# A change to a kernel

A Trainium2 kernel in raw Bass. Each change is traced through the code before it is run; then its result is given, and at the end why.

## The inputs

From the reference program:

~~~python
kernel_name = 'mk_dlrm_tower_d1_rec_r8_3a2b06'
~~~

The reference program's inputs, by name, type and shape:

~~~text
r_dense_features: float32 [512, 128]
ids: int32 [512, 26]
tbl_0: float32 [1000, 128]
tbl_1: float32 [12500, 128]
tbl_2: float32 [1250, 128]
tbl_3: float32 [1000, 128]
tbl_4: float32 [12500, 128]
tbl_5: float32 [1250, 128]
tbl_6: float32 [1000, 128]
tbl_7: float32 [125000, 128]
tbl_8: float32 [12500, 128]
tbl_9: float32 [1250, 128]
tbl_10: float32 [1250, 128]
tbl_11: float32 [1250, 128]
tbl_12: float32 [1250, 128]
tbl_13: float32 [12500, 128]
tbl_14: float32 [1250, 128]
tbl_15: float32 [1250, 128]
tbl_16: float32 [12500, 128]
tbl_17: float32 [12500, 128]
tbl_18: float32 [1000, 128]
tbl_19: float32 [1250, 128]
tbl_20: float32 [12500, 128]
tbl_21: float32 [1000, 128]
tbl_22: float32 [1250, 128]
tbl_23: float32 [12500, 128]
tbl_24: float32 [1000, 128]
tbl_25: float32 [1250, 128]
W_top1: float32 [607, 512]
b_top1: float32 [512]
W_top2: float32 [512, 256]
b_top2: float32 [256]
W_top3: float32 [256, 1]
~~~

## The kernel

This version passes the check below.

~~~python
import numpy as np
import concourse.bass as bass
from concourse import mybir
from contextlib import ExitStack
FP32 = mybir.dt.float32
FP32R = mybir.dt.float32r
BF16 = mybir.dt.bfloat16
INT32 = mybir.dt.int32
UINT32 = mybir.dt.uint32
ACT = mybir.ActivationFunctionType
ALU = mybir.AluOpType
P = 128
B = 512
D = 128
TABLE_ROWS = [1000, 12500, 1250, 1000, 12500, 1250, 1000, 125000, 12500, 1250, 1250, 1250, 1250,
              12500, 1250, 1250, 12500, 12500, 1000, 1250, 12500, 1000, 1250, 12500, 1000, 1250]
TABLES = len(TABLE_ROWS)
N = TABLES + 1
NPAD = 32
H1, H2 = 512, 256
F1, F2 = H1 // P, H2 // P
PAIRS = N * (N - 1) // 2
TILES = B // P
QUADS = P // NPAD
LOOKUP_FROM = [0, 0, 0, 0, 0, 0, 1, 1, 2]
LOOKUPS = len(LOOKUP_FROM)
EARLY_LOOKUPS = LOOKUP_FROM.count(0)
BY_SIZE = sorted(range(TABLES), key=lambda f: TABLE_ROWS[f])
LOOKED_UP = BY_SIZE[:LOOKUPS]
GATHERED = sorted(BY_SIZE[LOOKUPS:])
SLOT_FEATURES = [f + 1 for f in LOOKED_UP] + [0] + [f + 1 for f in GATHERED]
DENSE_SLOT = LOOKUPS
FILL = 4
HALF = (N - 1) // 2
VECS = HALF + 1
VEC_SLOTS = -(-VECS // QUADS)
def gathered_slots(tile):
    return range(sum(first <= tile for first in LOOKUP_FROM), N)
def turn_fills(tile):
    slots = gathered_slots(tile)
    n = -(-len(slots) // FILL)
    return [range(max(slots.start, N - FILL * (n - k)), N - FILL * (n - k - 1)) for k in range(n)]
GATHERS = [(tile, slot) for tile in range(TILES) for slot in gathered_slots(tile) if slot != DENSE_SLOT]
GROUPS = P // QUADS
BANK = 512
GRAM_BANKS = 3
TURN_BANKS = 3
ROUND_GROUPS = 16
ROUNDS = GROUPS // ROUND_GROUPS
CHUNKS = [-(-TABLE_ROWS[f] // P) for f in LOOKED_UP]
CHUNKS_MAX = max(CHUNKS)
CHUNK_BASE = [sum(CHUNKS[:u]) for u in range(LOOKUPS + 1)]
TABLE_BUFS = 3
ONEHOT_MAX = max(n * (B - first * P) for n, first in zip(CHUNKS, LOOKUP_FROM))
WARM_UPS = 18
KEEP_WARM = 4
ACT_QUADS = 1
ACT_CHUNKS = 1
def dve_chunks(u):
    n = CHUNKS[u] - ACT_CHUNKS
    return [range(0, n // 2), range(n // 2, n)]
def chunk_rows(u, c):
    full = CHUNKS[u] - 1
    return P if c < full else TABLE_ROWS[LOOKED_UP[u]] - full * P
def chunk_row_ids():
    p = np.arange(P)
    columns = [p * (CHUNKS[u] - 1) + c if c < CHUNKS[u] - 1 else p + P * c
               for u in range(LOOKUPS) for c in range(CHUNKS[u])]
    return np.stack(columns, axis=1).astype(np.float32)
def pair_row(a, b):
    a, b = min(a, b), max(a, b)
    return D + a * N - a * (a + 1) // 2 + (b - a - 1)
def interaction_rows():
    rows = np.full((P, VEC_SLOTS), D + PAIRS + D)
    for t in range(VECS):
        for m in range(N):
            n = t if t < HALF and t < m <= t + HALF else t + HALF
            if m != n and m != t and (t < HALF or m < HALF):
                rows[(t % QUADS) * NPAD + m, t // QUADS] = pair_row(SLOT_FEATURES[n], SLOT_FEATURES[m])
    return rows
def schedule():
    steps = []
    def prepare(u):
        if u < LOOKUPS:
            steps.append(("prepare", u))
    def lookup(u):
        if u < LOOKUPS:
            steps.append(("lookup", u))
    def turns(tile, first, last):
        steps.extend(("turn", tile, k) for k in range(len(turn_fills(tile)))[first:last])
    def warm():
        steps.append(("warm", sum(kind == "gram" for kind, *_ in steps)))
    early = EARLY_LOOKUPS
    prepare(0)
    prepare(1)
    for k in range(max(early, len(turn_fills(0)))):
        if k < early:
            lookup(k)
            if k + 2 < early:
                prepare(k + 2)
        turns(0, k, k + 1)
        if k == early - 2:
            prepare(early)
    warm()
    steps.append(("gram", 0, 0))
    turns(1, 0, 1)
    steps.append(("gram", 0, 1))
    turns(1, 1, 2)
    steps.append(("last_place", 0))
    prepare(early + 1)
    lookup(early)
    turns(1, 2, 4)
    lookup(early + 1)
    turns(1, 4, None)
    prepare(early + 2)
    for tile in range(1, TILES - 1):
        warm()
        steps.append(("gram", tile, 0))
        turns(tile + 1, 0, 1)
        steps += [("layer1", tile - 1), ("relu1", tile - 1)]
        turns(tile + 1, 1, 2)
        steps += [("gram", tile, 1), ("last_place", tile), ("layer2", tile - 1)]
        if tile == 1:
            lookup(early + 2)
        turns(tile + 1, 2, 3)
        steps.append(("relu2", tile - 1))
        if tile == TILES - 2:
            steps += [("layer1", tile), ("relu1", tile)]
        turns(tile + 1, 3, None)
        steps += [("layer3", tile - 1), ("copy_y", tile - 1)]
    tile = TILES - 1
    warm()
    steps += [("gram", tile, 0), ("gram", tile, 1), ("layer2", tile - 1), ("last_place", tile),
              ("relu2", tile - 1), ("layer1", tile), ("relu1", tile), ("layer3", tile - 1), ("copy_y", tile - 1),
              ("layer2", tile), ("relu2", tile), ("layer3", tile), ("copy_y", tile)]
    return steps
def dlrm_tower(nc, dense, ids, lookup_ids, row_ids, tables, w1_pairs, w1_dense, w2, w3, b1, b2,
               ident, low_mask, out):
    ctx = ExitStack()
    with ctx:
        def sb(name, shape, dt=FP32):
            return ctx.enter_context(nc.sbuf_tensor(name, shape, dt))
        def pb(name, shape):
            return ctx.enter_context(nc.psum_tensor(name, shape, FP32))
        def sem(name):
            return ctx.enter_context(nc.semaphore(name))
        ids_sb = sb("ids_sb", [P, TILES, TABLES], INT32)
        dense_sb = sb("dense_sb", [P, TILES, D])
        rows_sb = sb("rows_sb", [P, len(GATHERS), D])
        table_sb = sb("table_sb", [P, TABLE_BUFS, CHUNKS_MAX, D])
        lookup_ids_sb = sb("lookup_ids_sb", [P, TABLE_BUFS, B], INT32)
        high_sb = sb("high_sb", [P, 2, CHUNKS_MAX, D], FP32R)
        low_sb = sb("low_sb", [P, 2, CHUNKS_MAX, D], FP32R)
        row_ids_sb = sb("row_ids_sb", [P, CHUNK_BASE[LOOKUPS]])
        onehot_sb = sb("onehot_sb", [P, 2, ONEHOT_MAX], FP32R)
        zeros_sb = sb("zeros_sb", [P, BANK], BF16)
        ident_sb = sb("ident_sb", [P, P])
        mask_sb = sb("mask_sb", [P, HALF], INT32)
        w1p_sb = sb("w1p_sb", [P, VEC_SLOTS, H1])
        w1d_sb = sb("w1d_sb", [P, 2, H1])
        w2_sb = sb("w2_sb", [P, F1, H2])
        w3_sb = sb("w3_sb", [P, F2])
        b1_sb = sb("b1_sb", [P, F1])
        b2_sb = sb("b2_sb", [P, F2])
        feats = sb("feats", [P, B, NPAD])
        vecs = sb("vecs", [P, 2, VECS, GROUPS])
        pairs = sb("pairs", [P, VEC_SLOTS, 2, P])
        h1_sb = sb("h1_sb", [P, F1, P])
        h2_sb = sb("h2_sb", [P, F2, P])
        y_sb = table_sb[0:1, 0, 0:B // D, :].rearrange("p c d -> p (c d)")
        turn_ps = [pb(f"turn_ps{i}", [P, FILL, P]) for i in range(TURN_BANKS)]
        gram_ps = [pb(f"gram_ps{i}", [P, BANK]) for i in range(GRAM_BANKS)]
        h1_ps = pb("h1_ps", [P, F1, P])
        tail_ps = pb("tail_ps", [P, BANK])
        h2_ps = tail_ps[:, 0:H2].rearrange("p (f b) -> p f b", f=F2)
        y_ps = tail_ps[0:1, H2:H2 + P]
        def h1_bank(tile, f):
            return turn_ps[0][:, 0, :] if (tile, f) == (TILES - 1, F1 - 1) else h1_ps[:, f, :]
        def h2_bank(tile, c):
            return turn_ps[1][:, 0, :] if (tile, c) == (TILES - 1, F2 - 1) else h2_ps[:, c, :]
        ids_loaded = sem("ids_loaded")
        ident_loaded = sem("ident_loaded")
        dense_loaded = sem("dense_loaded")
        mask_loaded = sem("mask_loaded")
        row_ids_loaded = sem("row_ids_loaded")
        lookup_ids_loaded = [sem(f"lookup_ids_loaded{u}") for u in range(LOOKUPS)]
        table_loaded = [[sem(f"table_loaded{u}_{part}") for part in range(2)] for u in range(LOOKUPS)]
        w1p_loaded = sem("w1p_loaded")
        w1d_loaded = sem("w1d_loaded")
        w2_loaded = sem("w2_loaded")
        small_loaded = sem("small_loaded")
        rows_gathered = [[sem(f"rows_gathered{t}_{k}") for k in range(len(turn_fills(t)))]
                         for t in range(TILES)]
        high_split = sem("high_split")
        low_split = sem("low_split")
        distance_made = sem("distance_made")
        onehot_dve = sem("onehot_dve")
        onehot_act = sem("onehot_act")
        chunk_used = sem("chunk_used")
        slots_zeroed = sem("slots_zeroed")
        zeros_made = sem("zeros_made")
        w1d_summed = sem("w1d_summed")
        turned = sem("turned")
        copied_act = sem("copied_act")
        copied_dve = sem("copied_dve")
        gram_done = sem("gram_done")
        high_taken = sem("high_taken")
        low_taken = sem("low_taken")
        placed_act = sem("placed_act")
        placed_dve = sem("placed_dve")
        h1_done = sem("h1_done")
        h1_relu = sem("h1_relu")
        h2_done = sem("h2_done")
        h2_relu = sem("h2_relu")
        y_done = sem("y_done")
        y_copied = sem("y_copied")
        y_stored = sem("y_stored")
        def onehots(u, chunks):
            rows = B - LOOKUP_FROM[u] * P
            at = onehot_sb[:, u % 2, chunks[0] * rows:(chunks[-1] + 1) * rows]
            return at.rearrange("p (c b) -> p c b", b=rows)
        steps = schedule()
        fills = [step for step in steps if step[0] in ("lookup", "turn")]
        def copier(step):
            if step[0] == "lookup" or step[1] == 0:
                return "act"
            return "act" if step[2] % 2 else "dve"
        copied = {"act": copied_act, "dve": copied_dve}
        def copies(i, engine):
            return sum(copier(step) == engine for step in fills[:i])
        def wait_copied(engine, i):
            for name, copied_by in copied.items():
                if copies(i, name):
                    engine.wait_ge(copied_by, copies(i, name))
        def run(own):
            for kind, *args in steps:
                if kind in own:
                    own[kind](*args)
        def wait_filled(engine, i):
            if fills[i][0] == "lookup":
                engine.wait_ge(chunk_used, CHUNK_BASE[fills[i][1] + 1])
            else:
                engine.wait_ge(turned, sum(kind == "turn" for kind, *_ in fills[:i + 1]))
        block = ctx.enter_context(nc.Block())
        @block.sync
        def _(sp):
            def load_lookup(u):
                at, table, full = u % TABLE_BUFS, tables[LOOKED_UP[u]], CHUNKS[u] - 1
                if u >= TABLE_BUFS:
                    sp.wait_ge(onehot_act, ACT_CHUNKS * (u - TABLE_BUFS + 1))
                    sp.wait_ge(onehot_dve, 2 * (u - TABLE_BUFS + 1))
                    sp.wait_ge(low_split, 2 * (u - TABLE_BUFS + 1))
                sp.dma_start(lookup_ids_sb[:, at, :], lookup_ids[u:u + 1, :].to_broadcast([P, B])).then_inc(
                    lookup_ids_loaded[u], 16)
                by_chunk = table[0:full * P, :].rearrange("(p c) d -> p c d", c=full)
                for part, c in enumerate(dve_chunks(u)):
                    sp.dma_start(table_sb[:, at, c.start:c.stop, :],
                                 by_chunk[:, c.start:c.stop, :]).then_inc(table_loaded[u][part], 16)
                sp.dma_start(table_sb[0:chunk_rows(u, full), at, full, :],
                             table[full * P:, :]).then_inc(table_loaded[u][1], 16)
            sp.dma_start(ids_sb[:, :, :], ids).then_inc(ids_loaded, 16)
            sp.dma_start(row_ids_sb[:, :], row_ids).then_inc(row_ids_loaded, 16)
            load_lookup(0)
            sp.dma_start(ident_sb[:, :], ident).then_inc(ident_loaded, 16)
            sp.dma_start(dense_sb[:, :, :], dense).then_inc(dense_loaded, 16)
            for u in range(1, TABLE_BUFS):
                load_lookup(u)
            sp.dma_start(mask_sb[:, :], low_mask).then_inc(mask_loaded, 16)
            sp.dma_start(w1d_sb[:, :, :], w1_dense).then_inc(w1d_loaded, 16)
            sp.dma_start(b1_sb[:, :], b1).then_inc(small_loaded, 16)
            sp.dma_start(b2_sb[:, :], b2).then_inc(small_loaded, 16)
            sp.dma_start(w3_sb[:, :], w3).then_inc(small_loaded, 16)
            for u in range(TABLE_BUFS, LOOKUPS):
                load_lookup(u)
            sp.dma_start(w1p_sb[:, :, :], w1_pairs).then_inc(w1p_loaded, 16)
            sp.dma_start(w2_sb[:, :, :], w2).then_inc(w2_loaded, 16)
            sp.wait_ge(y_copied, TILES)
            sp.dma_start(out, y_sb[:, :]).then_inc(y_stored, 16)
            sp.wait_ge(y_stored, 16)
        @block.gpsimd
        def _(pool):
            pool.wait_ge(ids_loaded, 16)
            for tile in range(TILES):
                for k, slots in enumerate(turn_fills(tile)):
                    for slot in slots:
                        if slot != DENSE_SLOT:
                            f = SLOT_FEATURES[slot] - 1
                            pool.indirect_dma_start(
                                out=rows_sb[:, GATHERS.index((tile, slot)), :], out_offset=None, in_=tables[f],
                                in_offset=bass.IndirectOffsetOnAxis(
                                    ids_sb[:, tile, f:f + 1].bitcast(UINT32), 0),
                            ).then_inc(rows_gathered[tile][k], 16)
        @block.tensor
        def _(pe):
            def next_bank(step):
                i = fills.index(step)
                if i >= TURN_BANKS:
                    engine = copier(fills[i - TURN_BANKS])
                    pe.wait_ge(copied[engine], copies(i - TURN_BANKS + 1, engine))
                return turn_ps[i % TURN_BANKS]
            def turn(tile, k):
                bank, slots = next_bank(("turn", tile, k)), turn_fills(tile)[k]
                if tile == 0 and k == 0:
                    pe.wait_ge(ident_loaded, 16)
                    pe.wait_ge(dense_loaded, 16)
                if gathers := sum(slot != DENSE_SLOT for slot in slots):
                    pe.wait_ge(rows_gathered[tile][k], 16 * gathers)
                for n, slot in enumerate(slots):
                    rows = dense_sb[:, tile, :] if slot == DENSE_SLOT else rows_sb[:, GATHERS.index((tile, slot)), :]
                    last = nc.tensor.transpose(bank[:, n, :], rows, ident_sb[:, :])
                last.then_inc(turned, 1)
            def lookup(u):
                cols = slice(LOOKUP_FROM[u] * P, B)
                bank = next_bank(("lookup", u))[:, :, :].rearrange("p n b -> p (n b)")[:, cols]
                for c in range(CHUNKS[u]):
                    for part, chunks in enumerate(dve_chunks(u)):
                        if c == chunks[0]:
                            pe.wait_ge(high_split, 2 * u + part + 1)
                            pe.wait_ge(low_split, 2 * u + part + 1)
                            pe.wait_ge(onehot_dve, 2 * u + part + 1)
                    if c >= CHUNKS[u] - ACT_CHUNKS:
                        pe.wait_ge(onehot_act, ACT_CHUNKS * (u + 1) - (CHUNKS[u] - 1 - c))
                    rows = chunk_rows(u, c)
                    picked = onehots(u, [c])[0:rows, 0, :]
                    nc.tensor.matmul(bank, high_sb[0:rows, u % 2, c, :], picked, start=c == 0, stop=False)
                    nc.tensor.matmul(bank, low_sb[0:rows, u % 2, c, :], picked,
                                     start=False, stop=c == CHUNKS[u] - 1).then_inc(chunk_used, 1)
            def gram_round(tile, r):
                i = tile * ROUNDS + r
                if i == 0:
                    pe.wait_ge(slots_zeroed, 1)
                if r == 0:
                    needed = [("lookup", u) for u in range(LOOKUPS) if LOOKUP_FROM[u] <= tile]
                    needed += [("turn", tile, k) for k in range(len(turn_fills(tile)))]
                    wait_copied(pe, 1 + max(fills.index(step) for step in needed))
                if i >= GRAM_BANKS:
                    pe.wait_ge(low_taken, i - GRAM_BANKS + 1)
                for n in range(ROUND_GROUPS):
                    for q in range(QUADS):
                        b = tile * P + q * GROUPS + r * ROUND_GROUPS + n
                        last = nc.tensor.matmul(
                            gram_ps[i % GRAM_BANKS][q * NPAD:(q + 1) * NPAD, n * N:(n + 1) * N],
                            feats[:, b, :], feats[:, b, 0:N], start=True, stop=True)
                last.then_inc(gram_done, 1)
            def layer1(tile):
                cols = slice(tile * P, (tile + 1) * P)
                if tile == 0:
                    pe.wait_ge(w1p_loaded, 16)
                    pe.wait_ge(w1d_summed, 1)
                else:
                    pe.wait_ge(h1_relu, F1 * tile)
                pe.wait_ge(placed_dve, (tile + 1) * ROUNDS)
                pe.wait_ge(placed_act, (tile + 1) * ROUNDS)
                for f in range(F1):
                    fs = slice(f * P, (f + 1) * P)
                    nc.tensor.matmul(h1_bank(tile, f), w1d_sb[:, 0, fs], feats[:, cols, DENSE_SLOT],
                                     start=True, stop=False)
                    for s in range(VEC_SLOTS):
                        k = min(QUADS, VECS - s * QUADS) * NPAD
                        last = nc.tensor.matmul(h1_bank(tile, f), w1p_sb[0:k, s, fs], pairs[0:k, s, tile % 2, :],
                                                start=False, stop=s == VEC_SLOTS - 1)
                    if f >= F1 - 2:
                        last.then_inc(h1_done, 1)
            def layer2(tile):
                if tile == 0:
                    pe.wait_ge(w2_loaded, 16)
                else:
                    pe.wait_ge(h2_relu, F2 * tile)
                    pe.wait_ge(y_copied, tile)
                for c in range(F2):
                    for f in range(F1):
                        if c == 0:
                            pe.wait_ge(h1_relu, F1 * tile + f + 1)
                        last = nc.tensor.matmul(h2_bank(tile, c), w2_sb[:, f, c * P:(c + 1) * P], h1_sb[:, f, :],
                                                start=f == 0, stop=f == F1 - 1)
                    last.then_inc(h2_done, 1)
            def layer3(tile):
                if tile == 0:
                    pe.wait_ge(small_loaded, 48)
                for c in range(F2):
                    pe.wait_ge(h2_relu, F2 * tile + (c + 1 if tile == TILES - 1 else F2))
                    last = nc.tensor.matmul(y_ps, w3_sb[:, c:c + 1], h2_sb[:, c, :],
                                            start=c == 0, stop=c == F2 - 1)
                last.then_inc(y_done, 1)
            def warm(rounds):
                if rounds >= GRAM_BANKS:
                    pe.wait_ge(low_taken, rounds - GRAM_BANKS + 1)
                for _ in range(KEEP_WARM):
                    nc.tensor.matmul(gram_ps[rounds % GRAM_BANKS][:, :], zeros_sb[:, 0:P], zeros_sb[:, :],
                                     start=True, stop=True)
            pe.wait_ge(zeros_made, 1)
            for _ in range(WARM_UPS):
                nc.tensor.matmul(gram_ps[0][:, :], zeros_sb[:, 0:P], zeros_sb[:, :], start=True, stop=True)
            run({"lookup": lookup, "turn": turn, "gram": gram_round, "warm": warm,
                 "layer1": layer1, "layer2": layer2, "layer3": layer3})
        def copy_fill(copy, i):
            kind, which, *k = fills[i]
            if kind == "lookup":
                cols = slice(LOOKUP_FROM[which] * P, B)
                return copy(feats[:, cols, which], turn_ps[i % TURN_BANKS][:, :, :].rearrange("p n b -> p (n b)")[:, cols])
            slots = turn_fills(which)[k[0]]
            return copy(feats[:, which * P:(which + 1) * P, slots.start:slots.stop].rearrange("p b n -> p n b"),
                        turn_ps[i % TURN_BANKS][:, 0:len(slots), :])
        def gram_columns(tile, r, first, count):
            at = gram_ps[(tile * ROUNDS + r) % GRAM_BANKS][:, 0:ROUND_GROUPS * N].rearrange("p (g c) -> p g c", c=N)
            return at[:, :, first:first + count]
        def vec_places(tile, r, last):
            return vecs[:, tile % 2, 0:last, r * ROUND_GROUPS:(r + 1) * ROUND_GROUPS].rearrange("p t g -> p g t")
        def place(engine, copy, placed, tile, r, quads):
            engine.wait_ge(low_taken, tile * ROUNDS + r + 1)
            if r == 0 and tile >= 2:
                engine.wait_ge(h1_done, 2 * (tile - 1))
            first, end = r * ROUND_GROUPS, (r + 1) * ROUND_GROUPS
            for to in quads:
                slots = len(range(to, VECS, QUADS))
                for q in range(QUADS):
                    b = q * GROUPS
                    last = copy(pairs[to * NPAD:(to + 1) * NPAD, 0:slots, tile % 2, b + first:b + end],
                                vecs[q * NPAD:(q + 1) * NPAD, tile % 2, to:VECS:QUADS, first:end])
            last.then_inc(placed, 1)
        @block.scalar
        def _(act):
            def copy_out(*step):
                if copier(step) == "act":
                    i = fills.index(step)
                    wait_filled(act, i)
                    copy_fill(nc.scalar.copy, i).then_inc(copied_act, 1)
            def prepare(u):
                at, full, rest = u % TABLE_BUFS, CHUNKS[u] - 1, chunk_rows(u, CHUNKS[u] - 1)
                cols = slice(LOOKUP_FROM[u] * P, B)
                if u >= 2:
                    act.wait_ge(chunk_used, CHUNK_BASE[u - 1])
                for part, c in enumerate(dve_chunks(u)):
                    act.wait_ge(table_loaded[u][part], 16 * (part + 1))
                    last = nc.scalar.copy(high_sb[:, u % 2, c.start:c.stop, :], table_sb[:, at, c.start:c.stop, :])
                    if part == 1:
                        last = nc.scalar.copy(high_sb[0:rest, u % 2, full, :], table_sb[0:rest, at, full, :])
                    last.then_inc(high_split, 1)
                if u == 0:
                    act.wait_ge(row_ids_loaded, 16)
                act.wait_ge(lookup_ids_loaded[u], 16)
                chunks = range(CHUNKS[u] - ACT_CHUNKS, CHUNKS[u])
                for c in chunks:
                    row = CHUNK_BASE[u] + c
                    nc.scalar.activation(onehots(u, [c])[:, 0, :], lookup_ids_sb[:, at, cols], ACT.Abs,
                                         bias=row_ids_sb[:, row:row + 1], scale=-1.0).then_inc(distance_made, 1)
                for s, c in enumerate(chunks):
                    act.wait_ge(distance_made, u * ACT_CHUNKS + s + 1)
                    picked = onehots(u, [c])[:, 0, :]
                    nc.scalar.activation(picked, picked.bitcast(FP32), ACT.Relu,
                                         bias=1.0, scale=-1.0).then_inc(onehot_act, 1)
            def take_high(tile, r):
                i = tile * ROUNDS + r
                act.wait_ge(gram_done, i + 1)
                if r == 0 and tile >= 2:
                    act.wait_ge(placed_dve, (tile - 1) * ROUNDS)
                nc.scalar.copy(vec_places(tile, r, VECS), gram_columns(tile, r, HALF, VECS)).then_inc(high_taken, 1)
                if r > 0:
                    place_part(tile, r - 1)
            def place_part(tile, r):
                place(act, nc.scalar.copy, placed_act, tile, r, range(QUADS - ACT_QUADS, QUADS))
            def copy_y(tile):
                act.wait_ge(y_done, tile + 1)
                if tile == 0:
                    act.wait_ge(low_split, 2 * LOOKUPS)
                nc.scalar.copy(y_sb[:, tile * P:(tile + 1) * P], y_ps).then_inc(y_copied, 1)
            run({"prepare": prepare, "lookup": lambda u: copy_out("lookup", u),
                 "turn": lambda tile, k: copy_out("turn", tile, k), "gram": take_high,
                 "last_place": lambda tile: place_part(tile, ROUNDS - 1), "copy_y": copy_y})
        @block.vector
        def _(dve):
            def copy_out(*step):
                if copier(step) == "dve":
                    i = fills.index(step)
                    wait_filled(dve, i)
                    copy_fill(nc.vector.tensor_copy, i).then_inc(copied_dve, 1)
            def prepare(u):
                at, full, rest = u % TABLE_BUFS, CHUNKS[u] - 1, chunk_rows(u, CHUNKS[u] - 1)
                cols = slice(LOOKUP_FROM[u] * P, B)
                if u >= 2:
                    dve.wait_ge(chunk_used, CHUNK_BASE[u - 1])
                dve.wait_ge(lookup_ids_loaded[u], 16)
                for part, chunks in enumerate(dve_chunks(u)):
                    for c in chunks:
                        row = CHUNK_BASE[u] + c
                        last = nc.vector.tensor_scalar(onehots(u, [c])[:, 0, :], lookup_ids_sb[:, at, cols],
                                                       row_ids_sb[:, row:row + 1], None, ALU.is_equal)
                    last.then_inc(onehot_dve, 1)
                    dve.wait_ge(high_split, 2 * u + part + 1)
                    first, end = chunks.start, chunks.stop
                    last = nc.vector.tensor_tensor(low_sb[:, u % 2, first:end, :], table_sb[:, at, first:end, :],
                                                   high_sb[:, u % 2, first:end, :].bitcast(FP32), ALU.subtract)
                    if part == 1:
                        last = nc.vector.tensor_tensor(low_sb[0:rest, u % 2, full, :], table_sb[0:rest, at, full, :],
                                                       high_sb[0:rest, u % 2, full, :].bitcast(FP32), ALU.subtract)
                    last.then_inc(low_split, 1)
            def take_low(tile, r):
                i = tile * ROUNDS + r
                if i == 0:
                    dve.wait_ge(w1d_loaded, 16)
                    nc.vector.tensor_tensor(w1d_sb[:, 0, :], w1d_sb[:, 0, :], w1d_sb[:, 1, :],
                                            ALU.add).then_inc(w1d_summed, 1)
                    dve.wait_ge(mask_loaded, 16)
                dve.wait_ge(high_taken, i + 1)
                where = mask_sb[:, :].unsqueeze(1).to_broadcast([P, ROUND_GROUPS, HALF])
                nc.vector.copy_predicated(vec_places(tile, r, HALF), where,
                                          gram_columns(tile, r, 0, HALF)).then_inc(low_taken, 1)
                place(dve, nc.vector.tensor_copy, placed_dve, tile, r, range(QUADS - ACT_QUADS))
            def relu1(tile):
                if tile == 0:
                    dve.wait_ge(small_loaded, 48)
                else:
                    dve.wait_ge(h2_done, F2 * tile)
                for f in range(F1):
                    if f == 0:
                        dve.wait_ge(h1_done, 2 * tile + (1 if tile == TILES - 1 else 2))
                    elif f == F1 - 1:
                        dve.wait_ge(h1_done, 2 * tile + 2)
                    nc.vector.tensor_scalar(h1_sb[:, f, :], h1_bank(tile, f), b1_sb[:, f:f + 1], 0.0,
                                            ALU.add, ALU.max).then_inc(h1_relu, 1)
            def relu2(tile):
                if tile > 0:
                    dve.wait_ge(y_done, tile)
                for c in range(F2):
                    dve.wait_ge(h2_done, F2 * tile + (c + 1 if tile == TILES - 1 else F2))
                    nc.vector.tensor_scalar(h2_sb[:, c, :], h2_bank(tile, c), b2_sb[:, c:c + 1], 0.0,
                                            ALU.add, ALU.max).then_inc(h2_relu, 1)
            nc.vector.memset(zeros_sb[:, :], 0.0).then_inc(zeros_made, 1)
            nc.vector.memset(feats[:, :, N:NPAD], 0.0).then_inc(slots_zeroed, 1)
            dve.wait_ge(row_ids_loaded, 16)
            run({"prepare": prepare, "lookup": lambda u: copy_out("lookup", u),
                 "turn": lambda tile, k: copy_out("turn", tile, k), "gram": take_low,
                 "relu1": relu1, "relu2": relu2})
def kernel(**inputs):
    import concourse.bacc as bacc
    from concourse.bass_utils import run_bass_kernel_spmd
    host = {name: np.asarray(a) for name, a in inputs.items()}
    w1 = host["W_top1"]
    w1_padded = np.concatenate([w1, np.zeros((1, H1), w1.dtype)])
    m = np.arange(P)[:, None] % NPAD
    t = np.arange(HALF)[None, :]
    split = lambda a, parts: np.ascontiguousarray(a.reshape(parts, P, -1).transpose(1, 0, 2))
    arrays = {
        "dense": split(host["r_dense_features"], TILES),
        "ids": split(host["ids"], TILES),
        "lookup_ids": np.ascontiguousarray(host["ids"][:, LOOKED_UP].T),
        "row_ids": chunk_row_ids(),
        "w1_pairs": w1_padded[interaction_rows()],
        "w1_dense": np.ascontiguousarray(np.stack([w1[:D], w1[D + PAIRS:]], axis=1)),
        "w2": split(host["W_top2"], F1),
        "w3": np.ascontiguousarray(host["W_top3"].reshape(F2, P).T),
        "b1": np.ascontiguousarray(host["b_top1"].reshape(F1, P).T),
        "b2": np.ascontiguousarray(host["b_top2"].reshape(F2, P).T),
        "ident": np.eye(P, dtype=np.float32),
        "low_mask": ((m > t) & (m <= t + HALF)).astype(np.int32),
    }
    for f in range(TABLES):
        arrays[f"tbl_{f}"] = np.ascontiguousarray(host[f"tbl_{f}"])
    nc = bacc.Bacc("TRN2", target_bir_lowering=False, num_devices=1)
    aps = {name: nc.dram_tensor(f"in_{name}", a.shape, mybir.dt.from_np(a.dtype), kind="ExternalInput").ap()
           for name, a in arrays.items()}
    out = nc.dram_tensor("y", (1, B), FP32, kind="ExternalOutput").ap()
    tables = [aps.pop(f"tbl_{f}") for f in range(TABLES)]
    dlrm_tower(nc, tables=tables, out=out, **aps)
    result = run_bass_kernel_spmd(nc, [{f"in_{name}": a for name, a in arrays.items()}], core_ids=[0])
    return result.results[0]["y"].reshape(B, 1)
~~~

## The check

Each version is built for the chip and then run in the instruction-level simulator with its race detector on. The run must end, and the outputs must be finite and agree with the reference within bounds. A version can fail by a data race, a semaphore race, a deadlock, NaN or inf, wrong values, a read of memory that it has not written, or a refusal by the build. The simulator fills memory that was never written with NaN and refuses most reads of bytes that still belong to an earlier tile. The race detector takes semaphore waits and drains, with what follows from them, as order. Queue order serves between TensorE's matmuls and transposes, except in the row-tile case below; on another engine it does not order a compute instruction's write after an earlier compute instruction's read, whatever the distance. It also counts as data races, when nothing orders them, two engines on one PSUM bank and 32-partition quadrant, reads included; two matmuls from different row tiles of one tiling mode into one bank and quadrant; and two Pool instructions in which different Q7 cores both read or both write the same 16 partitions, the cores being counted from each operand's start partition. A wait on an engine's compute instruction covers its earlier compute instructions. Most reads of SBUF or PSUM bytes last written under another tensor's name are refused, padding included.

## Change 1, to the kernel above

~~~diff
--- before.py
+++ after.py
@@ -43,7 +43,7 @@
 GATHERS = [(tile, slot) for tile in range(TILES) for slot in gathered_slots(tile) if slot != DENSE_SLOT]
 GROUPS = P // QUADS
 BANK = 512
-GRAM_BANKS = 3
+GRAM_BANKS = 2
 TURN_BANKS = 3
 ROUND_GROUPS = 16
 ROUNDS = GROUPS // ROUND_GROUPS
@@ -54,7 +54,7 @@
 ONEHOT_MAX = max(n * (B - first * P) for n, first in zip(CHUNKS, LOOKUP_FROM))
 WARM_UPS = 18
 KEEP_WARM = 4
-ACT_QUADS = 1
+ACT_SLOTS = 2
 ACT_CHUNKS = 1
 def dve_chunks(u):
     n = CHUNKS[u] - ACT_CHUNKS
@@ -106,9 +106,9 @@
     turns(1, 0, 1)
     steps.append(("gram", 0, 1))
     turns(1, 1, 2)
-    steps.append(("last_place", 0))
     prepare(early + 1)
     lookup(early)
+    steps.append(("place", 0))
     turns(1, 2, 4)
     lookup(early + 1)
     turns(1, 4, None)
@@ -119,10 +119,11 @@
         turns(tile + 1, 0, 1)
         steps += [("layer1", tile - 1), ("relu1", tile - 1)]
         turns(tile + 1, 1, 2)
-        steps += [("gram", tile, 1), ("last_place", tile), ("layer2", tile - 1)]
+        steps += [("gram", tile, 1), ("layer2", tile - 1)]
         if tile == 1:
             lookup(early + 2)
         turns(tile + 1, 2, 3)
+        steps.append(("place", tile))
         steps.append(("relu2", tile - 1))
         if tile == TILES - 2:
             steps += [("layer1", tile), ("relu1", tile)]
@@ -130,7 +131,7 @@
         steps += [("layer3", tile - 1), ("copy_y", tile - 1)]
     tile = TILES - 1
     warm()
-    steps += [("gram", tile, 0), ("gram", tile, 1), ("layer2", tile - 1), ("last_place", tile),
+    steps += [("gram", tile, 0), ("gram", tile, 1), ("layer2", tile - 1), ("place", tile),
               ("relu2", tile - 1), ("layer1", tile), ("relu1", tile), ("layer3", tile - 1), ("copy_y", tile - 1),
               ("layer2", tile), ("relu2", tile), ("layer3", tile), ("copy_y", tile)]
     return steps
@@ -171,6 +172,7 @@
         turn_ps = [pb(f"turn_ps{i}", [P, FILL, P]) for i in range(TURN_BANKS)]
         gram_ps = [pb(f"gram_ps{i}", [P, BANK]) for i in range(GRAM_BANKS)]
         h1_ps = pb("h1_ps", [P, F1, P])
+        place_ps = pb("place_ps", [P, VEC_SLOTS, P])
         tail_ps = pb("tail_ps", [P, BANK])
         h2_ps = tail_ps[:, 0:H2].rearrange("p (f b) -> p f b", f=F2)
         y_ps = tail_ps[0:1, H2:H2 + P]
@@ -206,6 +208,7 @@
         gram_done = sem("gram_done")
         high_taken = sem("high_taken")
         low_taken = sem("low_taken")
+        place_done = sem("place_done")
         placed_act = sem("placed_act")
         placed_dve = sem("placed_dve")
         h1_done = sem("h1_done")
@@ -342,6 +345,19 @@
                             gram_ps[i % GRAM_BANKS][q * NPAD:(q + 1) * NPAD, n * N:(n + 1) * N],
                             feats[:, b, :], feats[:, b, 0:N], start=True, stop=True)
                 last.then_inc(gram_done, 1)
+            def place(tile):
+                pe.wait_ge(low_taken, (tile + 1) * ROUNDS)
+                if tile > 0:
+                    pe.wait_ge(placed_dve, tile)
+                    pe.wait_ge(placed_act, tile)
+                for q in range(QUADS):
+                    for to in range(QUADS):
+                        slots = len(range(to, VECS, QUADS))
+                        last = nc.tensor.matmul(
+                            place_ps[to * NPAD:(to + 1) * NPAD, 0:slots, q * GROUPS:(q + 1) * GROUPS],
+                            ident_sb[:, q * NPAD:(q + 1) * NPAD], vecs[:, tile % 2, to:VECS:QUADS, :],
+                            start=True, stop=True, tile_position=(0, to * NPAD))
+                last.then_inc(place_done, 1)
             def layer1(tile):
                 cols = slice(tile * P, (tile + 1) * P)
                 if tile == 0:
@@ -349,8 +365,8 @@
                     pe.wait_ge(w1d_summed, 1)
                 else:
                     pe.wait_ge(h1_relu, F1 * tile)
-                pe.wait_ge(placed_dve, (tile + 1) * ROUNDS)
-                pe.wait_ge(placed_act, (tile + 1) * ROUNDS)
+                pe.wait_ge(placed_dve, tile + 1)
+                pe.wait_ge(placed_act, tile + 1)
                 for f in range(F1):
                     fs = slice(f * P, (f + 1) * P)
                     nc.tensor.matmul(h1_bank(tile, f), w1d_sb[:, 0, fs], feats[:, cols, DENSE_SLOT],
@@ -391,7 +407,7 @@
             pe.wait_ge(zeros_made, 1)
             for _ in range(WARM_UPS):
                 nc.tensor.matmul(gram_ps[0][:, :], zeros_sb[:, 0:P], zeros_sb[:, :], start=True, stop=True)
-            run({"lookup": lookup, "turn": turn, "gram": gram_round, "warm": warm,
+            run({"lookup": lookup, "turn": turn, "gram": gram_round, "warm": warm, "place": place,
                  "layer1": layer1, "layer2": layer2, "layer3": layer3})
         def copy_fill(copy, i):
             kind, which, *k = fills[i]
@@ -406,17 +422,16 @@
             return at[:, :, first:first + count]
         def vec_places(tile, r, last):
             return vecs[:, tile % 2, 0:last, r * ROUND_GROUPS:(r + 1) * ROUND_GROUPS].rearrange("p t g -> p g t")
-        def place(engine, copy, placed, tile, r, quads):
-            engine.wait_ge(low_taken, tile * ROUNDS + r + 1)
-            if r == 0 and tile >= 2:
+        def place_out(engine, copy, placed, tile, slots):
+            engine.wait_ge(place_done, tile + 1)
+            if tile >= 2:
                 engine.wait_ge(h1_done, 2 * (tile - 1))
-            first, end = r * ROUND_GROUPS, (r + 1) * ROUND_GROUPS
-            for to in quads:
-                slots = len(range(to, VECS, QUADS))
-                for q in range(QUADS):
-                    b = q * GROUPS
-                    last = copy(pairs[to * NPAD:(to + 1) * NPAD, 0:slots, tile % 2, b + first:b + end],
-                                vecs[q * NPAD:(q + 1) * NPAD, tile % 2, to:VECS:QUADS, first:end])
+            whole = [s for s in slots if (s + 1) * QUADS <= VECS]
+            last = copy(pairs[:, whole[0]:whole[-1] + 1, tile % 2, :], place_ps[:, whole[0]:whole[-1] + 1, :])
+            for s in slots:
+                if s not in whole:
+                    k = (VECS - s * QUADS) * NPAD
+                    last = copy(pairs[0:k, s, tile % 2, :], place_ps[0:k, s, :])
             last.then_inc(placed, 1)
         @block.scalar
         def _(act):
@@ -453,12 +468,10 @@
                 i = tile * ROUNDS + r
                 act.wait_ge(gram_done, i + 1)
                 if r == 0 and tile >= 2:
-                    act.wait_ge(placed_dve, (tile - 1) * ROUNDS)
+                    act.wait_ge(place_done, tile - 1)
                 nc.scalar.copy(vec_places(tile, r, VECS), gram_columns(tile, r, HALF, VECS)).then_inc(high_taken, 1)
-                if r > 0:
-                    place_part(tile, r - 1)
-            def place_part(tile, r):
-                place(act, nc.scalar.copy, placed_act, tile, r, range(QUADS - ACT_QUADS, QUADS))
+            def place_part(tile):
+                place_out(act, nc.scalar.copy, placed_act, tile, range(ACT_SLOTS))
             def copy_y(tile):
                 act.wait_ge(y_done, tile + 1)
                 if tile == 0:
@@ -466,7 +479,7 @@
                 nc.scalar.copy(y_sb[:, tile * P:(tile + 1) * P], y_ps).then_inc(y_copied, 1)
             run({"prepare": prepare, "lookup": lambda u: copy_out("lookup", u),
                  "turn": lambda tile, k: copy_out("turn", tile, k), "gram": take_high,
-                 "last_place": lambda tile: place_part(tile, ROUNDS - 1), "copy_y": copy_y})
+                 "place": place_part, "copy_y": copy_y})
         @block.vector
         def _(dve):
             def copy_out(*step):
@@ -505,7 +518,8 @@
                 where = mask_sb[:, :].unsqueeze(1).to_broadcast([P, ROUND_GROUPS, HALF])
                 nc.vector.copy_predicated(vec_places(tile, r, HALF), where,
                                           gram_columns(tile, r, 0, HALF)).then_inc(low_taken, 1)
-                place(dve, nc.vector.tensor_copy, placed_dve, tile, r, range(QUADS - ACT_QUADS))
+            def place_part(tile):
+                place_out(dve, nc.vector.tensor_copy, placed_dve, tile, range(ACT_SLOTS, VEC_SLOTS))
             def relu1(tile):
                 if tile == 0:
                     dve.wait_ge(small_loaded, 48)
@@ -529,7 +543,7 @@
             nc.vector.memset(feats[:, :, N:NPAD], 0.0).then_inc(slots_zeroed, 1)
             dve.wait_ge(row_ids_loaded, 16)
             run({"prepare": prepare, "lookup": lambda u: copy_out("lookup", u),
-                 "turn": lambda tile, k: copy_out("turn", tile, k), "gram": take_low,
+                 "turn": lambda tile, k: copy_out("turn", tile, k), "gram": take_low, "place": place_part,
                  "relu1": relu1, "relu2": relu2})
 def kernel(**inputs):
     import concourse.bacc as bacc
~~~

### Trace

1. The diff, hunk by hunk.
- `GRAM_BANKS` 3 to 2: one `gram_ps` bank fewer; touches the `low_taken` waits in `gram_round` and `warm`.
- `ACT_QUADS` replaced by `ACT_SLOTS = 2`: the placement is split between ScalarE and VectorE by slot instead of by destination quadrant.
- Schedule: `last_place` steps become `place` steps, one per tile, at later positions.
- New PSUM tensor `place_ps` [128, 4, 128] fp32; new semaphore `place_done`.
- New TensorE `place(tile)`: 16 matmuls from `vecs` into `place_ps`, with `tile_position=(0, to * NPAD)`.
- `layer1` waits for `placed_dve` and `placed_act` at `tile + 1`.
- `place` becomes `place_out`: copies from `place_ps` to `pairs`.
- `take_high` waits on `place_done` at `tile - 1`; `place_part` is registered on ScalarE and VectorE.

2. Constants. N = 27, HALF = 13, VECS = 14, VEC_SLOTS = 4, QUADS = 4, GROUPS = 32, ROUNDS = 2, TILES = 4.

3. PSUM space. `turn_ps` is 3 tensors of 4 × 128 × 4 = 2048 bytes, `gram_ps` 2 × 2048, `h1_ps` 2048, `place_ps` 4 × 128 × 4 = 2048, `tail_ps` 2048. The sum is 8 × 2048 = 16384 bytes, the full 16 KiB of a partition. It fits, and with eight tensors of one bank each `place_ps` occupies exactly one bank.

4. Two gram banks. Round i uses bank i % 2 and waits `low_taken >= i - 1` for i ≥ 2. Round 2 needs 1, which is VectorE's `copy_predicated` of round 0 from bank 0. That instruction waited `high_taken >= 1`, so ScalarE's read of round 0 is covered too. Round 7 needs 6, the read of round 5 from bank 1. `warm(rounds)` is called with 0, 2, 4, 6 and waits 1, 3, 5 for the last three, each the last reader of bank 0. The reuse is ordered.

5. Operands of the new matmuls. The stationary operand `ident_sb[:, q*32:(q+1)*32]` is K = 128, M = 32, starting at partition 0. The moving operand `vecs[:, tile % 2, to:14:4, :]` has 4, 4, 3, 3 slots of 32 columns for to = 0..3. The output starts at partition `to * 32`, equal to the column of `tile_position`; the row position 0 equals the operands' start partition. All 16 matmuls use row tile 0, so queue order serves among them. The output is at most 128 columns in one bank. `ident_sb` was waited on in the first `turn`, which precedes `place(0)` on TensorE. How the builder treats the `tile_position` argument is not among the printed lines.

6. Values. The matmul gives out[m, s, g] = vecs[q*32 + m, to + 4s, g], written at partition to*32 + m, slot s, column q*32 + g. The old copy wrote `pairs[to*32.., s, tile % 2, q*32 + g]` from the same element. Every matmul has `start=True, stop=True`, so it overwrites its own elements and nothing accumulates. The contraction now runs over all 128 partitions of `vecs`, so a NaN in any of them would spread. The gram matmuls use M = 32 with `feats[:, :, N:NPAD]` zeroed, writing all 32 partitions of each quadrant, and `take_high` copies 14 columns for all 128 partitions over both rounds. `pe.wait_ge(low_taken, (tile + 1) * ROUNDS)` puts both rounds before the read: 2 for tile 0, 8 for tile 3. No unwritten byte enters.

7. Reads of `place_ps` that were never written? Slot 3 is written only for to = 0, 1, partitions 0 to 63. For VectorE `slots` is 2, 3: slot 2 is whole since 12 ≤ 14; slot 3 is not, k = (14 − 12) × 32 = 64, and the copy reads `place_ps[0:64, 3, :]`. ScalarE has slots 0, 1, both whole. `layer1` reads `pairs[0:64, 3]` for the last slot. Written and read ranges coincide.

8. Buffer reuse. `vecs[tile % 2]` is rewritten by `take_high(tile, 0)` after `place_done >= tile - 1`, the last matmul of `place(tile - 2)`; tile 2 needs 1, tile 3 needs 2. VectorE's write follows through `high_taken`. `pairs[tile % 2]` is rewritten after `h1_done >= 2 * (tile - 1)`, the end of `layer1(tile - 2)`, on both engines. `place_ps` is rewritten after `placed_dve >= tile` and `placed_act >= tile`; each engine increments once per tile, on its last copy. `layer1(tile)` needs `tile + 1` of each, so 4 for tile 3, which is reached. The old `place` wait on `low_taken` goes away on both engines, and it is implied by `place_done`.

9. Deadlock? All engines walk the same `steps` list. `place(0)` follows gram (0,1) and `lookup(6)`; `layer1(0)` comes in the trip for tile 1, after it. In the trip for tile 2, `place(2)` is appended before `layer1(2)`. For tile 3 the order is gram (3,1), `layer2(2)`, `place(3)`, `relu2(2)`, `layer1(3)`. `place_out` for tile 2 needs `layer1(0)`, for tile 3 `layer1(1)`, both earlier steps. Each wait refers to the same or an earlier step, in the direction TensorE to copier within a step, so no cycle forms.

10. Two readers of `place_ps`. For tile 0, ScalarE runs `engine.wait_ge(place_done, 1)` and then `copy(pairs[:, 0:2, 0, :], place_ps[:, 0:2, :])`, bytes 0 to 1023 of the bank on partitions 0 to 127. VectorE waits on the same `place_done >= 1` and runs `copy(pairs[:, 2:3, 0, :], place_ps[:, 2:3, :])`, bytes 1024 to 1535, also on all 128 partitions, then bytes 1536 to 2047 on partitions 0 to 63. Does any wait order these? `place_out` holds only the waits on `place_done` and `h1_done`, both TensorE semaphores. VectorE's earlier waits (`high_taken >= 2`, `high_split` in `prepare(7)`) name ScalarE instructions issued before its `place_part(0)`. ScalarE's earlier waits reach VectorE only through TensorE, up to `low_taken >= 2` and earlier steps. `placed_act` and `placed_dve` are waited on only by TensorE, afterwards. The two reads are unordered, in one bank, on all four quadrants. The Trainium skill, PSUM — Partial Sum Buffer, states that two engines on one bank and quadrant collide, a ScalarE read with a VectorE read included, even at disjoint columns, and the check counts the same pairing as a data race. The gram banks avoid this because `take_low` waits on `high_taken`; the old placement read `vecs` in SBUF, where concurrent reads by ScalarE and VectorE are harmless.

11. Weighing. Space, values, written ranges, reuse and wait order close in steps 3 to 9. The one uncertainty ahead of the run is whether the build accepts the strided matmul with `tile_position`, and the printed operands satisfy the stated rules. The fault in step 10 has no ordering on any schedule and is met at `place` of tile 0. The forecast is a data race: ScalarE and VectorE reading the `place_ps` bank together.

Verdict before the run: it fails with a data race (chance of passing: 4 in 100).

### Result

The version failed with a data race.

~~~text
PsumBankConflict: PSUM bank conflict (core 0): Activation READ(place_ps) and the earlier DVE READ(place_ps) both use PSUM bank 6, partitions 0-31, and nothing orders them: the earlier instruction is DVE instruction #92 and engine Activation is only synchronized with DVE instructions through #78.
Prior Instruction I-1789 : DVE TensorCopy out=[dt.float32@pairs_set+768:[[1024, 64], [1, 128]]] in=[dt.float32@place_ps_set+384:[[512, 64], [1, 128]]]  update:S[placed_dve]++1
Current Instruction I-1603 : ACT TensorCopy wait:S[place_done]>=1 out=[dt.float32@pairs_set:[[1024, 128], [256, 2], [1, 128]]] in=[dt.float32@place_ps_set:[[512, 128], [1, 256]]]  update:S[placed_act]++1
~~~

## Trying a fix

Step 10 found this fault: DVE TensorCopy I-1789 reads slot 3 (offset 384, 64 partitions) and ACT TensorCopy I-1603 slots 0 and 1 of `place_ps`, bank 6. Activation is synchronized with DVE only through #78, not #92. The repair needs one wait between the two reads.

~~~diff
--- before.py
+++ after.py
@@ -520,4 +520,5 @@
                                           gram_columns(tile, r, 0, HALF)).then_inc(low_taken, 1)
             def place_part(tile):
+                dve.wait_ge(placed_act, tile + 1)
                 place_out(dve, nc.vector.tensor_copy, placed_dve, tile, range(ACT_SLOTS, VEC_SLOTS))
             def relu1(tile):
~~~

ScalarE adds one to `placed_act` per tile, so `tile + 1` covers its read before VectorE starts, and 4 is reached for tile 3. TensorE waits on both counts before the next write. ScalarE's `place` waits on nothing VectorE does in that step or later, so no cycle forms. No memory is added. What remains is a second fault behind the first, in values or in the new matmuls, and none shows in the code. Chance of passing: 90 in 100.

The patched version passed the check.

The pass confirms that the one added wait, `dve.wait_ge(placed_act, tile + 1)`, closes the race and brings no deadlock; it was not run on a chip. The patch cures the fault and keeps the whole change. It gives up the overlap of the two engines' copies out of `place_ps`. A split by quadrant in `place_out` and the two `place_part` calls could keep that overlap.

## Why change 1 failed

The deciding rule comes from the check and from the Trainium skill, PSUM — Partial Sum Buffer: two engines may not use one bank and 32-partition quadrant together, reads and disjoint columns included. The original placement read `vecs` in SBUF, where this rule does not apply. By the same skill page a chip raises `PSUM_COLLISION` and mostly returns wrong data when such reads overlap.

The trace in hindsight. Step 10 decided it, and the message bears it out. Four side remarks are too wide, though the verdict does not rest on them. Step 1 puts every `place` step at a later position, but for tile 3 it stands where `last_place` stood. Step 9 says that all engines walk `steps`, but the sync and Pool blocks run their own loops. It also gives TensorE to copier as the direction within a step, but in `prepare` and `gram` steps VectorE waits for ScalarE through `high_split` and `high_taken`; the added wait has that same direction. Step 10 says that ScalarE's waits reach VectorE only through TensorE, but `table_loaded` also does so through the sync engine, which waits for `onehot_dve` and `low_split` before it loads; that covers only earlier `prepare` work. Step 5 left open how the builder treats `tile_position`; the result settles it, since the version was built and reached the simulator, and the patched version keeps those matmuls. That pass also supports steps 3, 4, 6, 7 and 8 and step 9's finding of no deadlock in the simulator, as the patch leaves the banks, matmuls and copies unchanged and only adds a wait.

To carry over. When a change splits the evacuation of one PSUM tensor between ScalarE and VectorE, compute the bank and 32-partition quadrants each copy touches: a split by columns inside one bank collides unless a wait orders the engines, while a split by quadrant does not.
